# A tidy-up pass over a raw-Bass GNN, attention and FFN kernel: the VectorE self-ordering semaphores, the statistics-load loop on the sync queue, the folded fc1 products on TensorE, and the VectorE scale helper

A Trainium2 kernel in raw Bass, reviewed for correctness before it was run.

## The reference

~~~python
import numpy as np
import jax
import jax.numpy as jnp
def _softmax(x, axis=-1):
    return jax.nn.softmax(x, axis=axis)
def _gelu(x):
    return jax.nn.gelu(x, approximate=True)
def _silu(x):
    return jax.nn.silu(x)
def _sigmoid(x):
    return jax.nn.sigmoid(x)
def _layernorm(x, axis=-1, eps=1e-05):
    m = jnp.mean(x, axis=axis, keepdims=True)
    v = jnp.var(x, axis=axis, keepdims=True)
    return (x - m) / jnp.sqrt(v + eps)
def _scatter_add(tgt, idx, src, axis=0):
    return tgt.at[idx].add(src)
def _segment_sum(src, seg, n):
    return jax.ops.segment_sum(src, seg, n)
kernel_name = 'mk_gps_d1_gnn_r8_907385'
def setup_inputs(seed: int=0):
    np.random.seed(seed)
    _w = jnp.asarray
    def _rec_inputs():
        import jax
        import jax.numpy as jnp
        _gk = jax.random.key(seed)
        x = -0.0002117 + 1 * jax.random.normal(jax.random.fold_in(_gk, 1), (6250, 512), jnp.float32)
        src = jax.random.randint(jax.random.fold_in(_gk, 2), (100000,), 0, 6250, jnp.int32)
        dst = jnp.minimum((6250 * jax.random.uniform(jax.random.fold_in(_gk, 3), (100000,)) ** 2.0).astype(jnp.int32), 49999)
        _o = jnp.argsort(dst, stable=True)
        src = src[_o]
        dst = dst[_o]
        return (x, src, dst)
    x, src, dst = _rec_inputs()
    def _L0_gnn_setup():
        import jax, jax.numpy as jnp
        import numpy as np
        N = 6250
        E = 50000
        D_IN = 512
        D_HID = 256
        D_OUT = 512
        key = jax.random.key(seed)
        k1, k2, k3, k4 = jax.random.split(key, 4)
        x = jax.random.normal(k1, (N, D_IN), dtype=jnp.float32)
        edge_index = jax.random.randint(k2, (2, E), 0, N, dtype=jnp.int64)
        W1 = jax.random.normal(k3, (D_IN, D_HID), dtype=jnp.float32) * (1.0 / np.sqrt(D_IN))
        b1 = jnp.zeros((D_HID,), dtype=jnp.float32)
        W2 = jax.random.normal(k4, (D_HID, D_OUT), dtype=jnp.float32) * (1.0 / np.sqrt(D_HID))
        b2 = jnp.zeros((D_OUT,), dtype=jnp.float32)
        return {'x': x, 'edge_index': edge_index, 'W1': W1, 'b1': b1, 'W2': W2, 'b2': b2}
    _L0_gnn_all = _L0_gnn_setup()
    _L0_gnn_in = {k: v for k, v in _L0_gnn_all.items() if k in ('W1', 'b1', 'W2', 'b2')}
    del _L0_gnn_all
    def _L0_mix_setup():
        import jax, jax.numpy as jnp
        import numpy as np
        B, T, DIM = (32, 392, 512)
        EMB = 512
        M = 256
        EPS_ATTN = 1e-08
        EPS_LN = 0.001
        def layernorm(x, g, b):
            mu = jnp.mean(x, axis=-1, keepdims=True)
            var = jnp.var(x, axis=-1, keepdims=True)
            return (x - mu) / jnp.sqrt(var + EPS_LN) * g + b
        def prm_exp(x, w):
            xd = jnp.sum(x * x, axis=-1, keepdims=True) / 2.0
            wtx = jnp.einsum('bti,mi->btm', x, w)
            return jnp.exp(wtx - xd) / jnp.sqrt(jnp.float32(M))
        key = jax.random.key(seed)
        ks = jax.random.split(key, 16)
        s_in = 1.0 / np.sqrt(DIM)
        s_emb = 1.0 / np.sqrt(EMB)
        x = jax.random.normal(ks[0], (B, T, DIM), dtype=jnp.float32)
        kqv_w = jax.random.normal(ks[1], (DIM, 3 * EMB), dtype=jnp.float32) * s_in
        kqv_b = jnp.zeros((3 * EMB,), dtype=jnp.float32)
        proj_w = jax.random.normal(ks[2], (EMB, EMB), dtype=jnp.float32) * s_emb
        proj_b = jnp.zeros((EMB,), dtype=jnp.float32)
        n1_g = jnp.ones((DIM,), dtype=jnp.float32)
        n1_b = jnp.zeros((DIM,), dtype=jnp.float32)
        n2_g = jnp.ones((EMB,), dtype=jnp.float32)
        n2_b = jnp.zeros((EMB,), dtype=jnp.float32)
        mlp_w1 = jax.random.normal(ks[3], (EMB, EMB), dtype=jnp.float32) * s_emb
        mlp_b1 = jnp.zeros((EMB,), dtype=jnp.float32)
        mlp_w2 = jax.random.normal(ks[4], (EMB, EMB), dtype=jnp.float32) * s_emb
        mlp_b2 = jnp.zeros((EMB,), dtype=jnp.float32)
        a = jax.random.normal(ks[5], (EMB, M), dtype=jnp.float32)
        q, _ = jnp.linalg.qr(a)
        w = q.T * jnp.sqrt(jnp.float32(M))
        return {'x': x, 'kqv_w': kqv_w, 'kqv_b': kqv_b, 'proj_w': proj_w, 'proj_b': proj_b, 'n1_g': n1_g, 'n1_b': n1_b, 'n2_g': n2_g, 'n2_b': n2_b, 'mlp_w1': mlp_w1, 'mlp_b1': mlp_b1, 'mlp_w2': mlp_w2, 'mlp_b2': mlp_b2, 'w': w}
    _L0_mix_all = _L0_mix_setup()
    _L0_mix_in = {k: v for k, v in _L0_mix_all.items() if k in ('kqv_w', 'kqv_b', 'proj_w', 'proj_b', 'n1_g', 'n1_b', 'n2_g', 'n2_b', 'mlp_w1', 'mlp_b1', 'mlp_w2', 'mlp_b2', 'w')}
    del _L0_mix_all
    def _L0_ffn_setup():
        import jax, jax.numpy as jnp
        import numpy as np
        def _haar_dwt2(x):
            a = x[:, ::2, ::2]
            b = x[:, ::2, 1::2]
            c = x[:, 1::2, ::2]
            d = x[:, 1::2, 1::2]
            ll = (a + b + c + d) * 0.5
            lh = (a + b - c - d) * 0.5
            hl = (a - b + c - d) * 0.5
            hh = (a - b - c + d) * 0.5
            return (ll, lh, hl, hh)
        def _haar_idwt2(ll, lh, hl, hh):
            a = (ll + lh + hl + hh) * 0.5
            b = (ll + lh - hl - hh) * 0.5
            c = (ll - lh + hl - hh) * 0.5
            d = (ll - lh - hl + hh) * 0.5
            B, H2, W2 = ll.shape
            out = jnp.zeros((B, 2 * H2, 2 * W2), ll.dtype)
            out = out.at[:, ::2, ::2].set(a)
            out = out.at[:, ::2, 1::2].set(b)
            out = out.at[:, 1::2, ::2].set(c)
            out = out.at[:, 1::2, 1::2].set(d)
            return out
        def _interp_linear_last(x, m):
            n = x.shape[-1]
            pos = jnp.linspace(0.0, 1.0, m, dtype=x.dtype) * (n - 1)
            i0 = jnp.clip(jnp.floor(pos).astype(jnp.int32), 0, n - 2)
            w = pos - i0.astype(x.dtype)
            return x[..., i0] * (1.0 - w) + x[..., i0 + 1] * w
        key = jax.random.key(seed)
        k0, k1, k2 = jax.random.split(key, 3)
        b, f, c, hidden = (128, 256, 512, 256)
        x = jax.random.normal(k0, (b, f, c), dtype=jnp.float32)
        fc1_w = jax.random.normal(k1, (hidden, c), dtype=jnp.float32) * 0.02
        fc1_b = jnp.zeros((hidden,), dtype=jnp.float32)
        fc2_w = jax.random.normal(k2, (c // 2, hidden), dtype=jnp.float32) * 0.02
        fc2_b = jnp.zeros((c // 2,), dtype=jnp.float32)
        return {'x': x, 'fc1_w': fc1_w, 'fc1_b': fc1_b, 'fc2_w': fc2_w, 'fc2_b': fc2_b}
    _L0_ffn_all = _L0_ffn_setup()
    _L0_ffn_in = {k: v for k, v in _L0_ffn_all.items() if k in ('fc1_w', 'fc1_b', 'fc2_w', 'fc2_b')}
    del _L0_ffn_all
    return {'x': x, 'src': src, 'dst': dst, 'L0_gnn_W1': _L0_gnn_in['W1'], 'L0_gnn_b1': _L0_gnn_in['b1'], 'L0_gnn_W2': _L0_gnn_in['W2'], 'L0_gnn_b2': _L0_gnn_in['b2'], 'L0_mix_kqv_w': _L0_mix_in['kqv_w'], 'L0_mix_kqv_b': _L0_mix_in['kqv_b'], 'L0_mix_proj_w': _L0_mix_in['proj_w'], 'L0_mix_proj_b': _L0_mix_in['proj_b'], 'L0_mix_n1_g': _L0_mix_in['n1_g'], 'L0_mix_n1_b': _L0_mix_in['n1_b'], 'L0_mix_n2_g': _L0_mix_in['n2_g'], 'L0_mix_n2_b': _L0_mix_in['n2_b'], 'L0_mix_mlp_w1': _L0_mix_in['mlp_w1'], 'L0_mix_mlp_b1': _L0_mix_in['mlp_b1'], 'L0_mix_mlp_w2': _L0_mix_in['mlp_w2'], 'L0_mix_mlp_b2': _L0_mix_in['mlp_b2'], 'L0_mix_w': _L0_mix_in['w'], 'L0_ffn_fc1_w': _L0_ffn_in['fc1_w'], 'L0_ffn_fc1_b': _L0_ffn_in['fc1_b'], 'L0_ffn_fc2_w': _L0_ffn_in['fc2_w'], 'L0_ffn_fc2_b': _L0_ffn_in['fc2_b']}
def reference(x, src, dst, L0_gnn_W1, L0_gnn_b1, L0_gnn_W2, L0_gnn_b2, L0_mix_kqv_w, L0_mix_kqv_b, L0_mix_proj_w, L0_mix_proj_b, L0_mix_n1_g, L0_mix_n1_b, L0_mix_n2_g, L0_mix_n2_b, L0_mix_mlp_w1, L0_mix_mlp_b1, L0_mix_mlp_w2, L0_mix_mlp_b2, L0_mix_w, L0_ffn_fc1_w, L0_ffn_fc1_b, L0_ffn_fc2_w, L0_ffn_fc2_b):
    import jax
    import jax.numpy as jnp
    def _L0_gnn_ref(x, edge_index, W1, b1, W2, b2):
        import jax, jax.numpy as jnp
        import numpy as np
        N = 6250
        E = 50000
        D_IN = 512
        D_HID = 256
        D_OUT = 512
        h = jax.nn.relu(x @ W1 + b1) @ W2 + b2
        row, col = (edge_index[0], edge_index[1])
        agg = jax.ops.segment_sum(h[col], row, num_segments=h.shape[0])
        return h + agg
    def _L0_mix_ref(x, kqv_w, kqv_b, proj_w, proj_b, n1_g, n1_b, n2_g, n2_b, mlp_w1, mlp_b1, mlp_w2, mlp_b2, w):
        import jax, jax.numpy as jnp
        import numpy as np
        B, T, DIM = (32, 392, 512)
        EMB = 512
        M = 256
        EPS_ATTN = 1e-08
        EPS_LN = 0.001
        def layernorm(x, g, b):
            mu = jnp.mean(x, axis=-1, keepdims=True)
            var = jnp.var(x, axis=-1, keepdims=True)
            return (x - mu) / jnp.sqrt(var + EPS_LN) * g + b
        def prm_exp(x, w):
            xd = jnp.sum(x * x, axis=-1, keepdims=True) / 2.0
            wtx = jnp.einsum('bti,mi->btm', x, w)
            return jnp.exp(wtx - xd) / jnp.sqrt(jnp.float32(M))
        h = layernorm(x, n1_g, n1_b)
        kqv = h @ kqv_w + kqv_b
        k, q, v = jnp.split(kqv, 3, axis=-1)
        kp = prm_exp(k, w)
        qp = prm_exp(q, w)
        D = jnp.einsum('btm,bm->bt', qp, jnp.sum(kp, axis=1))[..., None]
        kptv = jnp.einsum('btn,btm->bnm', v, kp)
        y = jnp.einsum('btm,bnm->btn', qp, kptv) / (D + EPS_ATTN)
        y = v + (y @ proj_w + proj_b)
        h2 = layernorm(y, n2_g, n2_b)
        h2 = jax.nn.gelu(h2 @ mlp_w1 + mlp_b1, approximate=False)
        h2 = h2 @ mlp_w2 + mlp_b2
        return y + h2
    def _L0_ffn_ref(x, fc1_w, fc1_b, fc2_w, fc2_b):
        import jax, jax.numpy as jnp
        import numpy as np
        def _haar_dwt2(x):
            a = x[:, ::2, ::2]
            b = x[:, ::2, 1::2]
            c = x[:, 1::2, ::2]
            d = x[:, 1::2, 1::2]
            ll = (a + b + c + d) * 0.5
            lh = (a + b - c - d) * 0.5
            hl = (a - b + c - d) * 0.5
            hh = (a - b - c + d) * 0.5
            return (ll, lh, hl, hh)
        def _haar_idwt2(ll, lh, hl, hh):
            a = (ll + lh + hl + hh) * 0.5
            b = (ll + lh - hl - hh) * 0.5
            c = (ll - lh + hl - hh) * 0.5
            d = (ll - lh - hl + hh) * 0.5
            B, H2, W2 = ll.shape
            out = jnp.zeros((B, 2 * H2, 2 * W2), ll.dtype)
            out = out.at[:, ::2, ::2].set(a)
            out = out.at[:, ::2, 1::2].set(b)
            out = out.at[:, 1::2, ::2].set(c)
            out = out.at[:, 1::2, 1::2].set(d)
            return out
        def _interp_linear_last(x, m):
            n = x.shape[-1]
            pos = jnp.linspace(0.0, 1.0, m, dtype=x.dtype) * (n - 1)
            i0 = jnp.clip(jnp.floor(pos).astype(jnp.int32), 0, n - 2)
            w = pos - i0.astype(x.dtype)
            return x[..., i0] * (1.0 - w) + x[..., i0 + 1] * w
        b, f, c = x.shape
        ll, lh, hl, hh = _haar_dwt2(x)
        ll_up = _interp_linear_last(ll, c)
        h = jax.nn.gelu(jnp.einsum('bfc,hc->bfh', ll_up, fc1_w) + fc1_b, approximate=False)
        ll_new = jnp.einsum('bfh,oh->bfo', h, fc2_w) + fc2_b
        return _haar_idwt2(ll_new, lh, hl, hh)
    edge_index = jnp.stack([src, dst])
    xn = _layernorm(x, axis=-1)
    x = x + _L0_gnn_ref(xn, edge_index, L0_gnn_W1, L0_gnn_b1, L0_gnn_W2, L0_gnn_b2) + _L0_mix_ref(xn[None], L0_mix_kqv_w, L0_mix_kqv_b, L0_mix_proj_w, L0_mix_proj_b, L0_mix_n1_g, L0_mix_n1_b, L0_mix_n2_g, L0_mix_n2_b, L0_mix_mlp_w1, L0_mix_mlp_b1, L0_mix_mlp_w2, L0_mix_mlp_b2, L0_mix_w)[0]
    x = x + _L0_ffn_ref(_layernorm(x, axis=-1)[None], L0_ffn_fc1_w, L0_ffn_fc1_b, L0_ffn_fc2_w, L0_ffn_fc2_b)[0]
    return x
_drawn_inputs = setup_inputs
def setup_inputs(seed=0):
    import zlib
    import numpy as np
    out = dict(_drawn_inputs(seed))
    spreads = {'L0_gnn_b1': (0.0, 0.1),
     'L0_gnn_b2': (0.0, 0.1),
     'L0_mix_kqv_b': (0.0, 0.494),
     'L0_mix_proj_b': (0.0, 0.524),
     'L0_mix_n1_g': (1.0, 0.536),
     'L0_mix_n1_b': (0.0, 0.532),
     'L0_mix_n2_g': (1.0, 0.6),
     'L0_mix_n2_b': (0.0, 0.8),
     'L0_mix_mlp_b1': (0.0, 0.8),
     'L0_mix_mlp_b2': (0.0, 0.613),
     'L0_ffn_fc1_b': (0.0, 0.8),
     'L0_ffn_fc2_b': (0.0, 0.8)}
    factors = {'L0_ffn_fc1_w': 8.0, 'L0_ffn_fc2_w': 8.0}
    for name, (base, spread) in spreads.items():
        noise = np.random.default_rng([zlib.crc32(name.encode()), seed]).standard_normal(out[name].shape)
        drawn = base * np.exp(spread * noise) if base else spread * noise
        out[name] = jnp.asarray(drawn.astype(out[name].dtype))
    for name, factor in factors.items():
        out[name] = (out[name] * factor).astype(out[name].dtype)
    return out
~~~

## The kernel before

This version passed the check below.

Parts that the change does not touch are left out, as marked.

~~~python
from contextlib import ExitStack
import numpy as np
import concourse.bass as bass
from concourse import mybir
F32, F32R, F16, I32, U16 = mybir.dt.float32, mybir.dt.float32r, mybir.dt.float16, mybir.dt.int32, mybir.dt.uint16
ALU, ACT = mybir.AluOpType, mybir.ActivationFunctionType
N, D, E = 6250, 512, 100000
P, NT = 125, 50
STEPS = NT // 2
HID, M, HL = 256, 256, 256
KC, KH = D // 128, HID // 128
RW = HID + 1
EC = E // P
EH = EC // 2
PAIRS = (E + NT * 255) // 256
GROUPS = 2 * PAIRS
SG = 20
PB, BATCHES = 6, 3
SP = PB * BATCHES
LAST = PAIRS - SP * (STEPS - 1)
LAST_BATCHES = [min(PB, LAST - i) for i in range(0, LAST, PB)]
ROUND = 12582912.0
WK, WR, WKW = 0, D, D + HID
WQ, WV, WQW = 0, D, 2 * D
EPS1, EPS2, EPS_ATTN = 1e-5, 1e-3, 1e-8
assert 0 < LAST <= SP and EC % (4 * SG) == 0
class Step:
    def __init__(self, phase, j, s):
        self.phase, self.j, self.s = phase, j, s
        self.u = j * 2 + s
        self.g = self.u + 25 * phase
    def uses(self, s=None):
        s = self.s if s is None else s
        return self.j + (13 - s) * self.phase
def phase_steps(eng, phase, emit):
    with eng.Fori(0, STEPS // 2) as j:
        emit(Step(phase, j, 0), False)
        emit(Step(phase, j, 1), False)
    emit(Step(phase, STEPS // 2, 0), True)
def phase_steps_ahead(eng, phase, emit):
    with eng.Fori(0, STEPS // 2 - 1) as j:
        emit(Step(phase, j, 0), True, False)
        emit(Step(phase, j, 1), True, False)
    emit(Step(phase, STEPS // 2 - 1, 0), True, False)
    emit(Step(phase, STEPS // 2 - 1, 1), False, False)
    emit(Step(phase, STEPS // 2, 0), False, True)
def build_program(nc, d):
    ctx = ExitStack()
    with ctx:
        def sb(name, words, dt=F32):
            return ctx.enter_context(nc.sbuf_tensor("sb_" + name, [128, words], dt))
        def new_sem(name):
            return ctx.enter_context(nc.semaphore("s_" + name))
        events, counters = {}, []
        def sem(name):
            counters.append(new_sem(name))
            return counters[-1]
# ... lines 58 to 64 left out
        ACC = sb("acc", NT * RW)
        EDGE_WORDS, LATE_WORDS, ATT_WORDS = 3 * EC + 6 * SG + 40, 2 * KC * (D + HID + M), 2 * KC * (2 * D + M)
        with ExitStack() as shared:
            WEIGHTS, STEP, CONST = (shared.enter_context(nc.sbuf_tensor("sb_" + name, [128, words], F32)) for name, words in (
                ("weights", LATE_WORDS + EDGE_WORDS + ATT_WORDS), ("step", 12424), ("const", 6850)))
        XT_WORDS = 2 * KC * 2 * P
# ... lines 71 to 73 left out
        XH, XL = sb("x_high", XT_WORDS), sb("x_low", XT_WORDS)
        sb("others", 12424 + 6850 - 2 * XT_WORDS)
        LATE = WEIGHTS[:, 0:LATE_WORDS]
        EDGE = WEIGHTS[:, LATE_WORDS:LATE_WORDS + EDGE_WORDS]
        ATT = WEIGHTS[:, LATE_WORDS + EDGE_WORDS:]
# ... lines 79 to 168 left out
        ve, rs, up, nm4, mv4 = s4_(2, 2), s4_(2, 2), s4_(2, 2), s4_(2, 2), s4_(2, 2, 2)
        nms, minus_half = s4_(2), s4_(2)
        interp, fc1_t = (o4[:, h].rearrange("p a (b c) -> p (a b) c", c=HL) for h in (0, 1))
        bank = [ctx.enter_context(nc.psum_tensor(f"bank{i}", [128, 512], F32)) for i in range(8)]
        BA, BB, BC, BD, BE, BF, BG, BH = bank
        def rows(t):
            return t.rearrange("(p t) f -> p t f", t=NT)
        x_d, out_d = rows(d["x"]), rows(d["out"])
        table = nc.dram_tensor("hidden_rows", [N, RW], F32).ap()
        y_d = nc.dram_tensor("y_rows", [N, D], F32).ap()
        z_d = nc.dram_tensor("z_rows", [N, D], F32).ap()
        sorted_d = nc.dram_tensor("sorted_edges", [128 * GROUPS, 2], I32).ap()
        sorted_v = sorted_d.rearrange("(p g) e -> p g e", g=GROUPS)
        chunks = lambda t: t.rearrange("(c p) n -> p c n", p=128)
        kqv = chunks(d["L0_mix_kqv_w"])
        col = lambda t: t.rearrange("(c p) -> p c", p=128)
        all_engines = sem("phase_end")
        pair = lambda name: [sem(name + "0"), sem(name + "1")]
        e_in, c_in, w2_in, proj_in, late_in, rows_in = (sem(n) for n in (
            "edges_in", "sort_consts_in", "weights2_in", "proj_in", "late_in", "late_rows_in"))
        w_in, prefill = new_sem("weights_in"), new_sem("blank_slots")
        xs_in, x_ld, xt_ld, x3_ld, y_ld, z_ld = (pair(n) for n in (
            "stat_x_in", "x_in", "xT_in", "x3_in", "y_in", "z_in"))
        r_st, y_st, z_st, o_st = (sem("r_stored"), *(pair(n) for n in ("y_stored", "z_stored", "out_stored")))
        idx_in = pair("idx_in")
        scattered = [new_sem(f"scattered{s}") for s in range(2)]
        gathered = [new_sem(f"gathered{k}") for k in range(BATCHES)]
        st_sum, st_mean, st_free = sem("stat_sums"), sem("stat_means"), sem("stat_x_used")
        onehots = sem("onehots")
        rank_mm, rank_used, staged = sem("rank_products"), sem("ranks_used"), sem("scatter_staged")
        split, k_mm, k_ok, w_mm, w_ok, sq, ex, nx, v_mm = (sem(n) for n in (
            "x_split", "kq_products", "kq_rows", "kqw_products", "kqw_rows", "kq_squared", "exps",
            "square_sums", "v_products"))
        (h_rows, tr, h_t, feat, feat_c, r_up, r_ok, kadd, hk_mm, qn, qt, qtc,
         y_mm, zadd, z_ok, m_mm, hits, g_mm) = (sem(n) for n in (
            "h_rows", "h_transposed", "hT", "features", "features_copied", "r_read", "r_rows", "kp_added",
            "hk_products", "q_scaled", "q_transposed", "qT", "y_products", "z_sums", "z_rows",
            "mlp2_products", "one_hots", "group_products"))
        g_add, lanes = pair("group_added"), sem("lanes")
        ring_free = [sem(f"ring_used{k}") for k in range(BATCHES)]
        a_cp, a_t, a_mm = sem("acc_staged"), sem("accT"), sem("w2_products")
        y_ok = pair("y_rows")
        accs_tr, accs_deg, x1_ok = pair("acc_stage_transposed"), pair("degrees_used"), pair("x1_rows")
        var_ok, rs_ok, sc_ok, xo, llr, ll_tr, ll_t, f1, gl, f2, dl, dm, xu, o_ok = (sem(n) for n in (
            "x1_variances", "x1_inverse_roots", "x1_scales", "odd_scaled", "ll_rows", "ll_transposed", "llT", "fc1",
            "gelu", "fc2", "delta", "delta_shifted", "x1_scaled", "out_rows"))
        def phase_end(eng, n):
            eng.drain().then_inc(all_engines, 1)
            wait(eng, all_engines, 4 * n)
        ev_fc = sem("fc_in")
        dve_self, pool_self = sem("dve_self"), sem("pool_self")
        dve_own = [sem(f"dve_own{i}") for i in range(5)]
        block = ctx.enter_context(nc.Block())
        @block.sync
        def _(sp):
            for c in counters:
                sp.sem_inc(c, 1)
            sp.sem_inc(ev("counters_set"), 1)
            sp.dma_start(src_i[0:P], d["src"].rearrange("(p j) -> p j", p=P)).then_inc(e_in, 16)
            sp.dma_start(dst_i[0:P], d["dst"].rearrange("(p j) -> p j", p=P)).then_inc(e_in, 16)
            for t, s in ((less[0:P], "less"), (upper[:, :], "upper"), (pick[:, :, :], "pick"),
                         (iota_g[:, :], "iota_g"), (iota_p[:, :], "iota_p"), (ident[:, :], "ident")):
                sp.dma_start(t, d["c_" + s]).then_inc(c_in, 16)
            def stat_load(j, s):
                sp.dma_start(xs[0:P, s], x_d[:, bass.ds(j * 4 + 2 * s, 2), :]).then_inc(xs_in[s], 16)
            def stat_step(t, more):
                if more:
                    after = t.j + 1
                    wait(sp, st_free, t.u + 1)
                    stat_load(after, t.s)
            stat_load(0, 0)
            stat_load(0, 1)
            SORTED_AT = 9
            with sp.Fori(0, SORTED_AT) as j:
                stat_step(Step(0, j, 0), True)
                stat_step(Step(0, j, 1), True)
            wait(sp, ev("slots1"), 1)
            for t, s in ((q_raw, kqv[:, :, D:2 * D]), (qt_raw, chunks(d["kq_t"][D:2 * D, :])),
                         (wt_b, chunks(d["w_t"])), (v_raw, kqv[:, :, 2 * D:3 * D])):
                sp.dma_start(t, s).then_inc(w2_in, 16)
            with sp.Fori(SORTED_AT, STEPS // 2 - 1) as j:
                stat_step(Step(0, j, 0), True)
                stat_step(Step(0, j, 1), True)
            stat_step(Step(0, STEPS // 2 - 1, 0), True)
            for t, s in ((fb2_bc, d["L0_ffn_fc2_b"].partition_broadcast(128)), (n2g, col(d["L0_mix_n2_g"])),
                         (n2b, col(d["L0_mix_n2_b"])), (m1b, col(d["L0_mix_mlp_b1"])), (f1b, col(d["L0_ffn_fc1_b"]))):
                sp.dma_start(t[:], s, allow_slow_non_contiguous=True).then_inc(rows_in, 16)
            phase_end(sp, 1)
            def load_rows(j, s):
                sp.dma_start(x_in[0:P, s], x_d[:, bass.ds(j * 4 + 2 * s, 2), :]).then_inc(x_ld[s], 16)
            def load_xt(j, s):
                sp.dma_start(xt[:, s].rearrange("p a b -> p (a b)"),
                             d["x_t"][:, bass.ds(j * (2 * KC * 2 * P) + s * (KC * 2 * P), KC * 2 * P)]).then_inc(xt_ld[s], 16)
            def attention_io(phase, before, store):
                def step(t, more, last):
                    before(t, more, t.j + 1)
                    store(t)
                phase_steps_ahead(sp, phase, step)
            def next_inputs1(t, more, after):
                if more:
                    wait(sp, w_mm, t.g * 2 + 2)
                    load_xt(after, t.s)
                    wait(sp, hk_mm, t.u + 1)
                    load_rows(after, t.s)
            def load_idx(j, s, n=2 * SP):
                sp.dma_start(idx[:, s, 0:n], sorted_v[:, bass.ds(j * (4 * SP) + s * (2 * SP), n), :]
                             ).then_inc(idx_in[s], 16)
            def next_inputs2(t, more, after):
                if more:
                    wait(sp, v_mm, t.u + 1)
                    load_xt(after, t.s)
                elif t.s == 1:
                    for s in (0, 1):
                        wait(sp, scattered[s], 16 * EC // 2)
                    load_idx(0, 0)
                    load_idx(0, 1)
            for s in (0, 1):
                load_xt(0, s)
                load_rows(0, s)
            table_v = rows(table)
            def store_r(t):
                wait(sp, r_ok, t.u + 1)
                sp.dma_start(table_v[:, bass.ds(t.u * 2, 2), :], acc[0:P, bass.ds(t.u * 2, 2), :]).then_inc(r_st, 16)
            attention_io(0, next_inputs1, store_r)
            wait(sp, w_mm, 2 * STEPS)
            for s in (0, 1):
                load_xt(0, s)
            sp.dma_start(proj_w, chunks(d["L0_mix_proj_w"])).then_inc(proj_in, 16)
            for t, s in ((mlp1_w, chunks(d["L0_mix_mlp_w1"])), (mlp2_w, chunks(d["L0_mix_mlp_w2"])),
                         (gnn2_w, chunks(d["L0_gnn_W2"])), (fc2_w, chunks(d["fc2_t"]))):
                sp.dma_start(t[:], s).then_inc(late_in, 16)
            wait(sp, r_st, 16 * STEPS)
            phase_end(sp, 2)
            def store_y(t):
# ... lines 303 to 326 left out
            for t, s in ((mb2_bc, "L0_mix_mlp_b2"), (b2_bc, "L0_gnn_b2")):
                sp.dma_start(t[:, :], d[s].partition_broadcast(128)).then_inc(rows_in, 16)
            with sp.Fori(0, STEPS // 2 - 1) as j:
                mlp_io(Step(0, j, 0), True)
                mlp_io(Step(0, j, 1), True)
            mlp_io(Step(0, STEPS // 2 - 1, 0), True, 2 * LAST)
            mlp_io(Step(0, STEPS // 2 - 1, 1), False)
            mlp_io(Step(0, STEPS // 2, 0), False)
            wait(sp, z_st[0], 16 * 13)
            wait(sp, z_st[1], 16 * 12)
# ... lines 337 to 354 left out
        def _(pool):
# ... lines 356 to 374 left out
            def scatter(j, s):
# ... lines 376 to 381 left out
                for k in range(SG):
                    pool.indirect_dma_start(
                        out=sorted_d, out_offset=bass.IndirectOffsetOnAxis(ap=stage_slot[0:P, s, k:k + 1], axis=0),
                        in_=stage_pay[0:P, s, 2 * k:2 * k + 2], in_offset=None).then_inc(scattered[s], 16)
            scatter(0, 0)
            scatter(0, 1)
            with pool.Fori(1, EC // SG // 4) as j:
                scatter(j, 0)
                scatter(j, 1)
            wait(pool, ev("slots1"), 1)
            with pool.Fori(EC // SG // 4, EC // SG // 2) as j:
                scatter(j, 0)
                scatter(j, 1)
            def gather(t, k, n):
# ... lines 396 to 398 left out
                for g in range(2 * n):
                    pool.indirect_dma_start(
                        out=ring[:, k, g], out_offset=None, in_=table,
                        in_offset=bass.IndirectOffsetOnAxis(ap=idx[:, t.s, k * 2 * PB + g, 0:1], axis=0)
                        ).then_inc(gathered[k], 16)
            def gather_step(t, last):
                for k, n in enumerate(LAST_BATCHES if last else [PB] * BATCHES):
                    gather(t, k, n)
            wait(pool, r_st, 16 * STEPS)
            wait(pool, v_mm, STEPS)
            for s in (0, 1):
                wait(pool, scattered[s], 8 * EC)
# ... lines 411 to 439 left out
        def _(pe):
# ... lines 441 to 650 left out
                groups(t, 1, batches[1])
                if not last:
                    transposes(next_step(t), h3)
                for k in range(2, len(batches)):
                    groups(t, k, batches[k])
            phase_steps(pe, 0, phase3)
            phase_end(pe, 4)
            def acc_transposes(t):
                wait(pe, a_cp, t.u + 1)
                wait(pe, a_t, t.u)
                for c in range(KH):
                    for m in (0, 1):
                        mm = pe.transpose(BF[:, c * 250 + m * P:c * 250 + (m + 1) * P],
                                          accs[0:P, t.s, m, c * 128:(c + 1) * 128], ident[0:P, 0:P])
                mm.then_inc(accs_tr[t.s], 1)
            def w2_products(t):
                wait(pe, a_t, t.u + 1)
                wait(pe, x1_ok[t.s], t.j)
                for m in (0, 1):
                    bk = ((BC, BD), (BA, BB))[t.s][m]
                    for c in range(KH):
                        mm = pe.matmul(bk[0:P, :], accT[:, t.s, c, m * P:(m + 1) * P], gnn2_w[:, c, :],
                                       start=c == 0, stop=c == KH - 1)
                mm.then_inc(a_mm, 1)
            def phase4(t, more, last):
                wait(pe, llr, t.u + 1)
                wait(pe, ll_t, t.u)
                for c in (0, 1):
                    mm = pe.transpose(BE[:, c * P:(c + 1) * P], ll[0:P, t.s, c * 128:(c + 1) * 128], ident[0:P, 0:P])
                mm.then_inc(ll_tr, 1)
                wait(pe, ll_t, t.u + 1)
                wait(pe, gl, t.u)
                for h in (0, 1):
                    for i in (0, 1):
                        mm = pe.matmul(BH[:, h * P:(h + 1) * P], fc1e[:, i, h * 128:(h + 1) * 128], llT[:, i, :],
                                       start=i == 0, stop=i == 1)
                mm.then_inc(f1, 1)
                if more:
                    acc_transposes(Step(0, t.j + 1, t.s))
                wait(pe, gl, t.u + 1)
                wait(pe, dl, t.u)
                for c in (0, 1):
                    mm = pe.matmul(BG[0:P, 0:HL], gT4[:, c, :], fc2_w[:, c, :], start=c == 0, stop=c == 1)
                mm.then_inc(f2, 1)
                if more:
                    w2_products(Step(0, t.j + 1, t.s))
            for s in (0, 1):
                acc_transposes(Step(0, 0, s))
                w2_products(Step(0, 0, s))
            wait(pe, ev_fc, 32)
            for i in range(2):
                chunks_of = range(i, i + 3)
                for k in chunks_of:
                    mm = pe.matmul(BE[:, i * HL:(i + 1) * HL], interp[:, k, i * 128:(i + 1) * 128], fc1_t[:, k, :],
                                   start=k == i, stop=k == i + 2)
            mm.then_inc(ev("pe_fc1"), 1)
            wait(pe, ev("a_fc1"), 1)
            phase_steps_ahead(pe, 0, phase4)
        @block.scalar
        def _(act):
            wait(act, ev("counters_set"), 1)
            wait(act, ev("consts"), 1)
            def stats(t, last):
                wait(act, xs_in[t.s], t.j * 16 + 16)
                for i in (0, 1):
                    act.activation(xs[0:P, t.s, i], xs[0:P, t.s, i], ACT.Copy,
                                   accum_out=sum_x[0:P, bass.ds(t.u * 2 + i, 1)]).then_inc(st_sum, 1)
                wait(act, st_sum, t.u * 2 + 2)
                act.activation(nmean[0:P, bass.ds(t.u * 2, 2)], sum_x[0:P, bass.ds(t.u * 2, 2)], ACT.Copy,
                               scale=-1.0 / D).then_inc(st_mean, 1)
                wait(act, st_mean, t.u + 1)
                for i in (0, 1):
                    mm = act.activation(xs[0:P, t.s, i], xs[0:P, t.s, i], ACT.Square, bias=nmean[0:P, bass.ds(t.u * 2 + i, 1)],
                                        accum_out=ssq[0:P, bass.ds(t.u * 2 + i, 1)])
                mm.then_inc(st_free, 1)
            phase_steps(act, 0, stats)
            wait(act, st_free, STEPS)
            act.activation(tmp_a[0:P, :], ssq[0:P, :], ACT.Sqrt, scale=1.0 / D, bias=eps_c[0:P, 0:1]).then_inc(ev("a_s1"), 1)
            wait(act, ev("v_var2"), 1)
            act.activation(sinv12[0:P, :], tmp_b[0:P, :], ACT.Sqrt, bias=eps_c[0:P, 1:2]).then_inc(ev("a_s2"), 1)
            phase_end(act, 1)
            def copy_hT(t, dst):
                for i, bk in ((0, BF), (1, BG)):
                    wait(act, tr, t.g * 2 + i + 1)
                    act.copy(dst[:, t.s, 2 * i:2 * i + 2, :].rearrange("p a b -> p (a b)"), bk[:, 0:500]).then_inc(h_t, 1)
            def exps(t, used):
                for m in (0, 1):
                    wait(act, k_ok, t.g * 2 + m + 1)
                    act.activation(kk[0:P, m], kk[0:P, m], ACT.Square, scale=0.5 ** 0.5,
                                   accum_out=hsq[0:P, m:m + 1]).then_inc(sq, 1)
                wait(act, sq, t.g * 2 + 2)
                act.activation(nxd[0:P, :], hsq[0:P, :], ACT.Copy, scale=-1.0).then_inc(nx, 1)
                wait(act, nx, t.g + 1)
                used(t)
                for m in (0, 1):
                    wait(act, w_ok, t.g * 2 + m + 1)
                    act.activation(kp[0:P, m], kw[0:P, m], ACT.Exp, bias=nxd[0:P, m:m + 1]).then_inc(ex, 1)
            def next_step(t):
                return Step(t.phase, t.j, 1) if t.s == 0 else Step(t.phase, t.j + 1, 0)
            phase_steps(act, 0, lambda t, last: exps(t, lambda t: wait(act, kadd, t.u)))
            phase_end(act, 2)
            def phase2(t, last):
                exps(t, lambda t: wait(act, qn, t.u))
                wait(act, qt, t.u + 1)
# ... lines 755 to 757 left out
            phase_end(act, 3)
            act.activation(tmp_a[0:P, :], mv[0:P, :, 1], ACT.Sqrt, bias=eps_c[0:P, 1:2]).then_inc(ev("a_s3"), 1)
            wait(act, ev("v_s3"), 1)
            def norm_rows(t):
# ... lines 762 to 815 left out
        def _(dve):
            wait(dve, ev("counters_set"), 1)
            n_self = [0]
            def seq(inst):
                n_self[0] += 1
                inst.then_inc(dve_self, 1)
                wait(dve, dve_self, n_self[0])
            def ts(out, in0, a, op0, b=None, op1=ALU.bypass):
                seq(dve.tensor_scalar(out, in0, a, b, op0, op1))
            dve.memset(ones[:, :], 1.0)
# ... lines 826 to 841 left out
            for b in range(NT):
                dve.tensor_scalar(onehot(b), blk_h[0:P], float(b), None, ALU.is_equal).then_inc(onehots, 1)
            dve.tensor_copy(payload[0:P, :, 0], dst_i[0:P])
            dve.tensor_copy(payload[0:P, :, 1], blk_q[0:P])
# ... lines 846 to 855 left out
            wait(dve, c_in, 6 * 16)
            dve.tensor_scalar(past[:, :], iota_g[:, :], end_g[:, 0:1], None, ALU.is_ge).then_inc(ev("past"), 1)
            seq(dve.tensor_tensor(first[:, :], incl[:, :], count[:, :], ALU.subtract))
            ts(base[:, :], base[:, :], 256.0, ALU.mult)
# ... lines 860 to 893 left out
            def gain(raw):
                for k in range(KC):
                    mm = dve.tensor_scalar(raw[:, k, :], raw[:, k, :], n1g[:, k:k + 1], None, ALU.mult)
                return mm
            wait(dve, w_in, 12 * 16)
# ... lines 899 to 904 left out
            def gains(name, raw, folded, bias, row, kq_cols, cols, row_bank, folds):
# ... lines 906 to 910 left out
                for c in range(KC):
                    dve.tensor_scalar(folded[:, c, :], folds[c // 2][:, (c % 2) * M:(c % 2 + 1) * M],
                                      n1g[:, c:c + 1], None, ALU.mult)
                seq(gain(raw))
                dve.drain().then_inc(ev(name + "_gained"), 1)
# ... lines 916 to 927 left out
            dve.drain().then_inc(ev("v_gained"), 1)
            wait(dve, st_free, STEPS)
            splits("q", q_raw, folded_q, bqw_bc, (BE, BF, BG), w2_parts, WQ, WQW)
            wait(dve, ev("v_mean"), 1)
# ... lines 932 to 944 left out
            class Chain:
                def __init__(self, s, per):
                    self.sem, self.per = s, per
                def start(self, t):
                    self.t, self.n = t, 0
                def __call__(self, inst):
                    self.n += 1
                    inst.then_inc(self.sem, 1)
                def wait(self):
                    wait(dve, self.sem, self.t.u * self.per + self.n)
            def next_step(t):
                return Step(t.phase, t.j, 1) if t.s == 0 else Step(t.phase, t.j + 1, 0)
# ... lines 957 to 967 left out
            def kqw_rows(t, m, bk, row, ready):
                wait(dve, w_mm, t.g * 2 + ready)
                wait(dve, ex, t.g * 2)
                dve.scalar_tensor_tensor(out=kw[0:P, m], in0=bk, scalar=s12[0:P, bass.ds(t.u * 2 + m, 1)],
                                         in1=row[0:P, :], op0=ALU.mult, op1=ALU.add).then_inc(w_ok, 1)
            own1 = Chain(dve_own[0], 2)
            class Once:
                def __call__(self, inst):
# ... lines 976 to 980 left out
            def phase1(t, last):
# ... lines 982 to 990 left out
                wait(dve, r_up, t.u * 2 + 2)
                dve.tensor_scalar(acc[0:P, bass.ds(t.u * 2, 2), 0:HID], rt[0:P], 0.0, None, ALU.max).then_inc(r_ok, 1)
                wait(dve, ex, t.g * 2 + 2)
                wait(dve, kadd, t.u)
                own1(dve.tensor_tensor(kps[0:P], kps[0:P], kp[0:P], ALU.add))
                wait(dve, hk_mm, t.u)
                for m in (0, 1):
                    mm = dve.tensor_scalar(kpn[0:P, m], kp[0:P, m], s12[0:P, bass.ds(t.u * 2 + m, 1)], None, ALU.mult)
                mm.then_inc(kadd, 1)
            phase_steps(dve, 0, phase1)
# ... lines 1001 to 1005 left out
            for s in (0, 1):
                split_x(Step(1, 0, s), split, STEPS, Once())
            wait(dve, ev("pe_kptv"), 1)
            for i, bk in ((0, BA), (1, BB)):
# ... lines 1010 to 1015 left out
            def row_stats(rows_sb, t, own):
                for m in (0, 1):
                    own(dve.bn_stats(stat6[0:P, m, :], rows_sb[:, m, :]))
                own.wait()
                own(dve.tensor_scalar(tiny[0:1, 0:1], stat6[0:1, 0, 0:1], 1.0, None, ALU.mult))
                for m in (0, 1):
                    own(dve.bn_aggr(mvs[0:P, m, :], stat6[0:P, m, :]))
                own.wait()
                return dve.tensor_copy(mv[0:P, bass.ds(t.u * 2, 2), :], mvs[0:P])
            own2 = Chain(dve_own[1], 13)
            def q_rows(t):
                for m in (0, 1):
                    kq_rows(t, m, bq_bc)
                for m in (0, 1):
                    kqw_rows(t, m, BB[0:P, m * M:(m + 1) * M], bqw_bc, 2)
            q_rows(Step(1, 0, 0))
            def phase2(t, more, last):
                own2.start(t)
                for m in (0, 1):
                    wait(dve, ex, t.g * 2 + m + 1)
                    own2(dve.scalar_tensor_tensor(out=junk[0:P, m], in0=kp[0:P, m], scalar=1.0, in1=ks_bc[0:P, :],
                                                  op0=ALU.mult, op1=ALU.mult, accum_out=den[0:P, m:m + 1]))
                own2.wait()
                own2(dve.tensor_scalar(den[0:P, :], den[0:P, :], 256.0 * EPS_ATTN, None, ALU.add))
                own2.wait()
                own2(dve.reciprocal(rden[0:P, :], den[0:P, :]))
                own2.wait()
                own2(dve.tensor_tensor(rden[0:P, :], rden[0:P, :], sinv12[0:P, bass.ds(t.u * 2, 2)], ALU.mult))
                own2.wait()
                wait(dve, qt, t.u)
                for m in (0, 1):
                    mm = dve.tensor_scalar(kpn[0:P, m], kp[0:P, m], rden[0:P, m:m + 1], None, ALU.mult)
                mm.then_inc(qn, 1)
                if not last:
                    q_rows(next_step(t))
                if more:
                    split_x(Step(1, t.j + 1, t.s), v_mm, t.u + 1, own2)
                else:
                    own2(dve.memset(quiet[0:1, last:last + 1], 0.0))
                wait(dve, y_mm, t.u + 1)
                wait(dve, y_st[t.s], t.j * 16)
                for m, bk in enumerate(((BC, BD), (BG, BH))[t.s]):
                    own2(dve.scalar_tensor_tensor(out=y_out[0:P, t.s, m], in0=bk[0:P, :], scalar=s12[0:P, bass.ds(t.u * 2 + m, 1)],
                                                  in1=bvp_bc[0:P, :], op0=ALU.mult, op1=ALU.add))
                own2.wait()
                row_stats(y_out[0:P, t.s], t, own2).then_inc(y_ok[t.s], 1)
            phase_steps_ahead(dve, 1, phase2)
            wait(dve, ev("pe_mbias"), 1)
            dve.tensor_tensor(m1b[:, :], m1b[:, :], BE[:, 0:KC], ALU.add)
            for k in range(KC):
                dve.tensor_scalar(mlp1_w[:, k, :], mlp1_w[:, k, :], n2g[:, k:k + 1], None, ALU.mult)
            phase_end(dve, 3)
            def scales(root_done, eps_name):
                wait(dve, ev(root_done), 1)
                seq(dve.reciprocal(s12[0:P, :], tmp_a[0:P, :]))
                seq(dve.scalar_tensor_tensor(out=nm12[0:P, :], in0=mv[0:P, :, 0], scalar=-1.0, in1=s12[0:P, :],
                                             op0=ALU.mult, op1=ALU.mult))
            scales("a_s3", None)
            dve.drain().then_inc(ev("v_s3"), 1)
            own3 = Chain(dve_own[2], 2)
            def step_lanes(t, n=SP):
                wait(dve, idx_in[t.s], t.j * 16 + 16)
                dve.tensor_copy(lane_f[:, t.s, 0:2 * n], idx[:, t.s, 0:2 * n, 1]).then_inc(lanes, 1)
            def one_hots(t, k, n=PB):
                wait(dve, lanes, t.u + 1)
                wait(dve, ring_free[k], t.u)
                dve.tensor_tensor(hit[k][:, 0:2 * n, :], iota_p.unsqueeze(1).to_broadcast([128, 2 * n, P]),
                                  lane_f[:, t.s, k * 2 * PB:(k * PB + n) * 2].unsqueeze(2).to_broadcast([128, 2 * n, P]),
                                  ALU.is_equal).then_inc(hits, 1)
            def add_groups(t, k, n):
                i = t.s * BATCHES + k
                first_pair = t.j * (2 * SP) + i * PB
                _, offs = nc.values_load_multi_w_load_instructions(
                    pair_off[0:1, bass.ds(first_pair, n)], engines=[mybir.EngineType.DVE],
                    min_val=0, max_val=(NT - 1) * RW)
                flat_acc = ACC[0:P, :]
                for g in range(n):
                    at = i * PB + g
                    wait(dve, g_mm, first_pair + g + 1)
                    wait(dve, g_add[1 - at % 2], t.j * SP + (at + 1) // 2)
                    dst = flat_acc[:, bass.ds(offs[g], RW)]
                    dve.tensor_tensor(dst, dst, (BE, BH)[at % 2][0:P, 0:RW], ALU.add).then_inc(g_add[at % 2], 1)
            step_lanes(Step(0, 0, 0))
            one_hots(Step(0, 0, 0), 0)
            wait(dve, rows_in, 7 * 16)
            def phase3(t, last):
                own3.start(t)
                batches = LAST_BATCHES if last else [PB] * BATCHES
                wait(dve, x3_ld[t.s], t.j * 16 + 16)
                wait(dve, y_ld[t.s], t.j * 16 + 16)
                wait(dve, z_st[t.s], t.j * 16)
                dve.tensor_tensor(z3[0:P, t.s], x3[0:P, t.s], y3[0:P, t.s], ALU.add).then_inc(zadd, 1)
                wait(dve, zadd, t.u + 1)
                own3(dve.tensor_tensor(z3[0:P, t.s], z3[0:P, t.s], mb2_bc[0:P, :].unsqueeze(1).to_broadcast([P, 2, D]),
                                       ALU.add))
                one_hots(t, 1, batches[1])
                if not last:
                    add_groups(t, 0, batches[0])
                    one_hots(t, 2)
                own3.wait()
                wait(dve, m_mm, t.u + 1)
                for m, bk in ((0, BC), (1, BD)):
                    mm = dve.tensor_tensor(z3[0:P, t.s, m], z3[0:P, t.s, m], bk[0:P, :], ALU.add)
                    if m == 0:
                        own3(mm)
                mm.then_inc(z_ok, 1)
                if last:
                    add_groups(t, 0, batches[0])
                add_groups(t, 1, batches[1])
# ... lines 1125 to 1130 left out
            phase_end(dve, 4)
            own4 = Chain(dve_own[3], 9)
            seq(dve.tensor_scalar(fb2_bc[:, :], fb2_bc[:, :], 0.5, None, ALU.mult))
            def add_b2(t):
                wait(dve, z_ld[t.s], t.j * 16 + 16)
# ... lines 1136 to 1141 left out
            def x1_rows(t, free, own):
# ... lines 1143 to 1152 left out
                own.wait()
                own(dve.tensor_scalar(tiny[0:1, 0:1], stat6[0:1, 0, 0:1], 1.0, None, ALU.mult))
                for m in (0, 1):
                    own(dve.bn_aggr(mv4[0:P, t.s, m, :], stat6[0:P, m, :]))
                own.wait()
                dve.tensor_scalar(ve[0:P, t.s], mv4[0:P, t.s, :, 1], EPS1, None, ALU.add).then_inc(var_ok, 1)
            def ll_rows(t, free, own):
                wait(dve, rs_ok, t.u + 1)
                own(dve.scalar_tensor_tensor(out=nm4[0:P, t.s], in0=mv4[0:P, t.s, :, 0], scalar=-1.0, in1=rs[0:P, t.s],
                                             op0=ALU.mult, op1=ALU.mult))
                dve.tensor_scalar(up[0:P, t.s], rs[0:P, t.s], 1.0, None, ALU.add).then_inc(sc_ok, 1)
                own.wait()
                own(dve.tensor_scalar(nms[0:P, t.s:t.s + 1], nm4[0:P, t.s, 0:1], nm4[0:P, t.s, 1:2], 2.0, ALU.add, ALU.mult))
# ... lines 1166 to 1173 left out
            def phase4(t, last):
# ... lines 1175 to 1189 left out
                for m in (0, 1):
                    mm = dve.tensor_scalar(dlm[0:P, m], dlt[0:P], nm4[0:P, t.s, m:m + 1], None, ALU.add)
                mm.then_inc(dm, 1)
                if not last:
# ... lines 1194 to 1198 left out
IN_SHAPES = {
# ... lines 1200 to 1205 left out
def shape_constants():
    k = np.arange(128)
    c = {
        "less": (np.arange(P)[:, None] < np.arange(P)[None, :]).astype(np.float16),
        "upper": ((k[:, None] < NT) & (k[:, None] < (k[None, :] % 64))).astype(np.float32),
        "iota_g": np.tile(np.arange(PAIRS, dtype=np.float32), (128, 1)),
        "iota_p": np.tile(np.arange(P, dtype=np.float32), (128, 1)),
        "ident": np.eye(128, dtype=np.float32),
        "blank": np.tile(np.array([0, 128], np.int32), GROUPS),
    }
    weight = np.where(k < 64, 128, 1)[:, None] * ((k % 64)[:, None] == np.arange(NT)[None, :])
    c["pick"] = np.broadcast_to(weight[:, :, None], (128, NT, P)).astype(np.float16)
    at = np.linspace(0.0, 1.0, D, dtype=np.float32) * np.float32(D // 2 - 1)
    low = np.clip(np.floor(at).astype(np.int32), 0, D // 2 - 2)
# ... lines 1220 to 1225 left out
def kernel(**inputs):
    import concourse.bacc as bacc
    from concourse.bass_utils import run_bass_kernel_spmd
    arrays = {name: np.ascontiguousarray(inputs[name]) for name in IN_SHAPES}
    x = arrays["x"].reshape(P, STEPS, 2, KC, 128)
    arrays["x_t"] = np.ascontiguousarray(x.transpose(4, 1, 3, 2, 0)).reshape(128, N * KC)
    arrays["kq_t"] = np.ascontiguousarray(arrays["L0_mix_kqv_w"][:, 0:2 * D].T)
# ... lines 1233 to 1237 left out
    d = {name: nc.dram_tensor(name, a.shape, mybir.dt.from_np(a.dtype), kind="ExternalInput").ap()
         for name, a in arrays.items()}
    d["out"] = nc.dram_tensor("out", (N, D), F32, kind="ExternalOutput").ap()
# ... lines 1241 to 1244 left out
~~~

## The change

The change removes leftovers without altering the program's work. The pool of VectorE self-ordering semaphores is sized to the four phase chains that use it. The split point of the phase-0 load loop gets a local-style name, a one-use range variable in the folded fc1 products is inlined, and an unused parameter is dropped from the helper that computes the inverse norms and scaled negative means.

~~~diff
--- before.py
+++ after.py
@@ -216,9 +216,9 @@
             eng.drain().then_inc(all_engines, 1)
             wait(eng, all_engines, 4 * n)
         ev_fc = sem("fc_in")
         dve_self, pool_self = sem("dve_self"), sem("pool_self")
-        dve_own = [sem(f"dve_own{i}") for i in range(5)]
+        dve_own = [sem(f"dve_own{i}") for i in range(4)]
         block = ctx.enter_context(nc.Block())
         @block.sync
         def _(sp):
             for c in counters:
@@ -237,17 +237,17 @@
                     wait(sp, st_free, t.u + 1)
                     stat_load(after, t.s)
             stat_load(0, 0)
             stat_load(0, 1)
-            SORTED_AT = 9
-            with sp.Fori(0, SORTED_AT) as j:
+            sorted_at = 9
+            with sp.Fori(0, sorted_at) as j:
                 stat_step(Step(0, j, 0), True)
                 stat_step(Step(0, j, 1), True)
             wait(sp, ev("slots1"), 1)
             for t, s in ((q_raw, kqv[:, :, D:2 * D]), (qt_raw, chunks(d["kq_t"][D:2 * D, :])),
                          (wt_b, chunks(d["w_t"])), (v_raw, kqv[:, :, 2 * D:3 * D])):
                 sp.dma_start(t, s).then_inc(w2_in, 16)
-            with sp.Fori(SORTED_AT, STEPS // 2 - 1) as j:
+            with sp.Fori(sorted_at, STEPS // 2 - 1) as j:
                 stat_step(Step(0, j, 0), True)
                 stat_step(Step(0, j, 1), True)
             stat_step(Step(0, STEPS // 2 - 1, 0), True)
             for t, s in ((fb2_bc, d["L0_ffn_fc2_b"].partition_broadcast(128)), (n2g, col(d["L0_mix_n2_g"])),
@@ -698,10 +698,9 @@
                 acc_transposes(Step(0, 0, s))
                 w2_products(Step(0, 0, s))
             wait(pe, ev_fc, 32)
             for i in range(2):
-                chunks_of = range(i, i + 3)
-                for k in chunks_of:
+                for k in range(i, i + 3):
                     mm = pe.matmul(BE[:, i * HL:(i + 1) * HL], interp[:, k, i * 128:(i + 1) * 128], fc1_t[:, k, :],
                                    start=k == i, stop=k == i + 2)
             mm.then_inc(ev("pe_fc1"), 1)
             wait(pe, ev("a_fc1"), 1)
@@ -1064,14 +1063,14 @@
             dve.tensor_tensor(m1b[:, :], m1b[:, :], BE[:, 0:KC], ALU.add)
             for k in range(KC):
                 dve.tensor_scalar(mlp1_w[:, k, :], mlp1_w[:, k, :], n2g[:, k:k + 1], None, ALU.mult)
             phase_end(dve, 3)
-            def scales(root_done, eps_name):
+            def scales(root_done):
                 wait(dve, ev(root_done), 1)
                 seq(dve.reciprocal(s12[0:P, :], tmp_a[0:P, :]))
                 seq(dve.scalar_tensor_tensor(out=nm12[0:P, :], in0=mv[0:P, :, 0], scalar=-1.0, in1=s12[0:P, :],
                                              op0=ALU.mult, op1=ALU.mult))
-            scales("a_s3", None)
+            scales("a_s3")
             dve.drain().then_inc(ev("v_s3"), 1)
             own3 = Chain(dve_own[2], 2)
             def step_lanes(t, n=SP):
                 wait(dve, idx_in[t.s], t.j * 16 + 16)
~~~

## The check

The check is the build for the chip, then a run in the instruction-level simulator with its race detector on. The run must end, and the outputs must be finite and agree with the reference within bounds. The ways it can end:

A. it passes
B. a data race: two accesses to the same memory (SBUF, PSUM or DRAM) that nothing orders, a PSUM bank conflict among them
C. a semaphore race: a wait that different increments can meet, or an increment or clear that is not ordered with a wait and can change what the wait sees
D. deadlock or hang: instructions wait on each other for ever, whether the build finds the cycle, the simulator stops, or the run times out
E. NaN or inf turns up in an output or on the way
F. wrong values: finite, but they differ from the reference by more than the check allows
G. a read of memory that was never written or still holds another tile's data, or an access out of bounds
H. the build refuses the kernel: no space, an operand or instruction that the hardware rules do not allow, or a check of the builder such as low-precision accumulation
I. the chip stops the program with an error

## The review, before the run

The edits fall in four places. For each, the question is whether the emitted instruction stream or any count changes.

**`dve_own`, five semaphores to four.** The uses shown are `Chain(dve_own[0], 2)`, `Chain(dve_own[1], 13)`, `Chain(dve_own[2], 2)` and `Chain(dve_own[3], 9)`, indices 0 to 3, one chain per phase. An index 4 in an elided line would raise an IndexError while the program is built.
- own2: two `den` sums, the epsilon add, the reciprocal and the `sinv12` product make 5. One from `split_x` or the `quiet` memset, two `y_out` rows and five in `row_stats` bring it to 13, which matches `per`.
- own3: the `mb2_bc` add and the `m == 0` add make 2, which matches.
- own4: the visible calls are tiny plus two `bn_aggr` in `x1_rows`, and `nm4` and `nms` in `ll_rows`. They sit under an `own` parameter. The elided lines can supply the rest of 9, and nothing visible needs a fifth chain.
- Steps issued ahead of a loop use `Once()`, as in `split_x(Step(1, 0, s), split, STEPS, Once())`. That also needs no fifth semaphore.

**Counter initialisation.** `sem` appends to `counters`, and sync runs `for c in counters: sp.sem_inc(c, 1)` before `sp.sem_inc(ev("counters_set"), 1)`. The list is one shorter, so one `sem_inc` disappears. Each surviving counter still gets its own increment, and the visible ScalarE and VectorE streams still wait on `counters_set` first. No wait is expressed through the length of the list. A later semaphore may get another hardware number, but code refers to handles. Using fewer semaphores cannot exceed the limit.

**`sorted_at`.** It is a plain Python local with the same value, 9, and both loops that use it are renamed. `STEPS // 2` is 12.
- The first loop covers j = 0..8 and issues 18 loads.
- The second covers j = 9..10 and issues 4.
- The tail at j = 11 issues one, and the two initial loads precede them, so the total is 25 = STEPS.
- Slot 0 receives 13 loads and slot 1 receives 12. ScalarE waits for `t.j * 16 + 16`, up to 13 × 16 on slot 0 and 12 × 16 on slot 1.
- Each reload still waits for `st_free` at `t.u + 1`, so the `xs` slot is not overwritten while Square reads it.
- The `wait(sp, ev("slots1"), 1)` and the four `w2_in` loads remain between the two loops.

**fc1 products.** `for k in range(i, i + 3)` gives k = 0,1,2 and then 1,2,3, as before. `start=k == i` and `stop=k == i + 2` still mark the first and last of each group. Both groups write bank `BE`. The second group's start clears the written bits of the bank only after the first group's last product, and the data remains, in line with the Trainium skill's PSUM page. `wait(pe, ev_fc, 32)` and the `pe_fc1` increment on the final matmul stay.

**`scales`.** `eps_name` was not read in the body. The definition and the visible call both become one-argument. The body keeps both `seq` calls, so `n_self` and `dve_self` advance exactly as before, and `v_s3` still follows a drain. A second two-argument call in an elided line would be a TypeError. The earlier roots `a_s1` and `a_s2` are consumed before this definition, and phase 4 produces `rs` per step, so no second call is expected.

**Buffers, banks, numerics.** No allocation, access pattern, dtype, engine choice or bank changes. No wait threshold changes. The simulated stream differs only by the missing increment of a semaphore that nothing visible waits on, so the race detector sees the same orderings on all data.

**Least trust.** The elided VectorE lines, around `split_x` and the phase-4 body, deserve the least trust, since a hidden `dve_own[4]` or second `scales` call would stop the build. The four visible chains cover the phases that use one, and the counts of own2 and own3 close without another.

Chances: A 96%, B 0.5%, C 0.5%, D 0.5%, E 0.2%, F 0.3%, G 0.2%, H 1.7%, I 0.1%.

Forecast: A

## The result

The version passed the check.

## Which parts matter

Each of these was run through the same check:

- the change without its part at lines 220 to 220 (from `dve_own = [sem(f"dve_own{i}") for i in range(5)]`) of the kernel before: passed the check

## Why

The change alters no access pattern, dtype, bank or wait threshold. Apart from possibly different hardware numbers for semaphores created later, the only difference in what the engines execute is one missing `sem_inc` on the sync queue. The version before and the version after both passed. The version with every edit except `for i in range(4)` also passed, so five or four semaphores makes no difference to the check.

**Semaphore pool.** The visible uses are `Chain(dve_own[0], 2)`, `Chain(dve_own[1], 13)`, `Chain(dve_own[2], 2)` and `Chain(dve_own[3], 9)`, so index 3 is the highest. The passing build shows that no executed line reads `dve_own[4]`. A pool of `range(3)` would have raised an IndexError at `Chain(dve_own[3], 9)` while the program was built (not run).

**Chain totals.** `wait(dve, self.sem, self.t.u * self.per + self.n)` is right only if each earlier step made exactly `per` increments. For own2, five come before the split, one from `split_x` or the `quiet` memset, two from `y_out` and five from `row_stats`, which is 13. The single increment of `split_x` is inferred, since its body is not printed. Sharing one semaphore between two chains would break these totals (not run); the change shares none.

**Initial counts.** `sem` appends to `counters`, and sync runs `for c in counters: sp.sem_inc(c, 1)` before `sp.sem_inc(ev("counters_set"), 1)`. The list and its increments shrink together, so each remaining counter keeps its one starting increment. The visible ScalarE and VectorE streams still begin by waiting on `counters_set`.

**Statistics loads.** `sorted_at = 9` gives 18 loads in the first loop and 4 in the second. With 2 before the loops and 1 after, the total is 25, which is `STEPS`. Slot 0 gets 13 and slot 1 gets 12, matching `wait(act, xs_in[t.s], t.j * 16 + 16)`. Each reload follows `wait(sp, st_free, t.u + 1)`, so Square has finished with the slot. Renaming only one of the two uses would have left an undefined name at build time (not run). The name is local to the sync function, so other engine streams could not depend on it.

**Folded fc1 products.** `for k in range(i, i + 3)` still yields 0, 1, 2 and then 1, 2, 3, so `start=k == i` and `stop=k == i + 2` mark the ends of each group. Both groups use bank `BE` in disjoint column halves. The second start comes after the first group's last product, so no partial sum is still open when the bank's written bits are cleared. Writing `range(i, i + 2)` would have dropped the last chunk of each group and never set `stop` (not run).

**Scale helper.** `eps_name` was not read in the body, and the definition and call changed together. Both `seq` calls remain, so `dve_self` advances as before, and `dve.drain().then_inc(ev("v_s3"), 1)` still follows. Leaving `None` in the call would have raised a TypeError at build (not run).

**Not settled.** The rename, the inlining and the helper edit were not run separately. Their safety rests on the passing combination and on reading the code. The build cannot exclude a stale reference in a line that never executes.

## On a chip

No run shown was on a chip, so hardware timing stays open. The Trainium skill's "ScalarE: Activation LUTs" page reports measured `exp` errors of up to 165 ULP for inputs in [1,2), and this kernel uses `ACT.Exp` and `ACT.Sqrt`. Reading the code, no chip-side risk is visible in the change itself, since it alters no engine work or wait threshold, drops one starting increment and at most renumbers semaphores created later.

## The review in hindsight

The forecast was right. The deciding step was to ask of each edit "whether the emitted instruction stream or any count changes", and then to back the answers with numbers where counts were involved: chain indices 0 to 3, own2 adding up to 13, and 25 loads split 13 and 12. It also found the one real difference, the lost `sem_inc`, and explained why it is harmless. The extra run bears that out, since five semaphores and four both pass.

There are two small gaps. The review says of `sorted_at` that "both loops that use it are renamed". It did not add that the old name could be used further down the same sync function, where lines are left out, although it raised that possibility for `dve_own[4]` and `scales`. The name's scope would have limited the question to that one function. It also lists nominal thresholds such as 13 × 16 without relating them to the extra starting count given to every counter. That relation depends on the `wait` helper, whose body is not printed. Neither gap affects the result.

## What to carry to other kernels

In a clean-up change, classify each edit by what reaches the engines: nothing, different operands, a different count, or a different order. When a semaphore pool shrinks, list every index used and check each loop over the list of semaphores, because initialisation may depend on it. For renames and dropped parameters, find every use within the name's scope, since a leftover that executes would stop the build or pick up an outer name. Where matmul groups share a PSUM bank, list the loop indices and compare them with the start and stop conditions.
